# A change to a kernel

A Trainium2 kernel in raw Bass. Each change is traced through the code before it is run; then its result is given, and at the end why.

## The inputs

From the reference program:

~~~python
kernel_name = 'mk_flamingo_gated_d1_seqx_r4_e6a9f2'
~~~

The reference program's inputs, by name, type and shape:

~~~text
x: float32 [4, 512, 256]
ctx_1024: float32 [4, 1024, 256]
g_xattn: float32 [1]
g_ffn: float32 [1]
L0_xattn_cos: float32 [1024, 32]
L0_xattn_sin: float32 [1024, 32]
L0_xattn_ln_lat_g: float32 [256]
L0_xattn_ln_lat_b: float32 [256]
L0_xattn_ln_ctx_g: float32 [256]
L0_xattn_ln_ctx_b: float32 [256]
L0_xattn_Wq: float32 [256, 1024]
L0_xattn_Wkv: float32 [256, 2048]
L0_xattn_Wo: float32 [1024, 256]
L0_xattn_bo: float32 [256]
L0_ffn_w1: float32 [4, 256, 1024]
L0_ffn_b1: float32 [4, 1024]
L0_ffn_w2: float32 [4, 1024, 256]
L0_ffn_b2: float32 [4, 256]
L0_ffn_wr: float32 [256, 4]
L0_ffn_br: float32 [4]
~~~

## The kernel

This version passes the check below. Parts that the changes do not touch are left out, as marked.

~~~python
from contextlib import ExitStack
import concourse.bass as bass
from concourse import mybir
ALU = mybir.AluOpType
ACT = mybir.ActivationFunctionType
F32 = mybir.dt.float32
F32R = mybir.dt.float32r
EPS = 1e-5
CLIP = 11.0
EXP_LOW, EXP_HIGH = 1.6701700790245659e-05, 59874.14171519782
def flamingo_kernel(nc, x, ctx_in, g_xattn, g_ffn, cos, sin, lat_g, lat_b, ctx_g, ctx_b, w_q, w_kv, w_o, b_o,
                    w_1, b_1, w_2, b_2, w_r, b_r, out):
    P = 128
    B, N, D = x.shape
# ... lines 15 to 17 left out
    DH = 2 * HALF
    E, _, HID = w_1.shape
    KT = D // P
    UNITS = INNER // (4 * DH)
    UW = 4 * DH
    ST = S // P
    NT = N // P
# ... lines 25 to 27 left out
    PAIRS = 2 * UNITS
    MT = HID // P
    EARLY = (B - 1) * NT
    TS = 256
    TOKENS = B * N
    JOBS = (2 * TOKENS) // TS + E - 1
    FULL = (2 * EARLY * P) // TS - E + 1
    OPEN = FULL + E
    DONE = (2 * EARLY * P) // TS + E
# ... lines 37 to 39 left out
    with ExitStack() as stack:
# ... lines 41 to 92 left out
        owner = sb("owner", [OPEN], mybir.dt.int32)
        owner2 = sb("owner2", [JOBS - OPEN], mybir.dt.int32)
# ... lines 95 to 123 left out
        f_rank = f_gates[:, 144:208].rearrange("p (t e) -> p t e", e=E)
# ... lines 125 to 143 left out
        r_pos = temp[:, 144:192].rearrange("p (t e) -> p t e", e=E)
# ... lines 145 to 159 left out
        r_cmp = temp[:, 324:324 + EARLY * 2 * E * E].rearrange("p (t e j) -> p t e j", e=E, j=2 * E)
        r_bias = temp[:, 560:560 + E * OPEN * MT].rearrange("p (e k m) -> p e k m", e=E, k=OPEN)
# ... lines 162 to 287 left out
        ld_p = [sem(f"ld_p{i}") for i in range(5)]
        p_high = sem("p_high")
        p_low = sem("p_low")
        h_mm = sem("h_mm")
        h_act = sem("h_act")
        h_high = sem("h_high")
        h_higha = sem("h_higha")
        h_ready = sem("h_ready")
        y_mm = sem("y_mm")
        fin = sem("fin")
        stored = sem("stored")
        def step_no(b, u, s):
            return b * BS + (u * STEPS + s)
        def tile_no(b, t):
            return b * ST + t
        def kv_no(b, u, t):
            return b * BS + (u * ST + t)
        def pair_no(b, p):
            return b * PAIRS + p
        QH = N // 2
        TURN = BS - ST - 6
        NORM, SCALE, LOAD = TURN - 1, TURN - 2, TURN - 4
        L_TURN = TURN + ST
        L_AGG, L_NORM = SCALE - NT - 1, SCALE
        def wait(eng, semaphore, count):
            if count > 0:
                eng.wait_ge(semaphore, count)
        def k_part(u, t, part):
            return kst[:, u % 2, :, part, t * P:(t + 1) * P]
        X_TURN = STEPS
        R_RANK = X_TURN + 3
        SCATTER = 2 * STEPS
        ACT_HIGHS = (1, 2, 3, 5, 7)
# ... lines 321 to 327 stand in the diff
        WO_AT = 4
        PIECES = KT + 2 * E
        RAW_OF = (0, 1, 2, 3, 4, 0, 1, 2, 0, 1)
        def piece_raw(piece):
            i = RAW_OF[piece]
            return (temp, acc[:, 0, :], acc[:, 1, :], wraw[:, 0:1024], wraw[:, 1024:2048])[i]
        def piece_turn(piece):
            return RAW_OF[:piece + 1].count(RAW_OF[piece])
        def piece_of(piece, part):
            if piece < KT:
                return w1_of(0, piece, part)
            at = (piece - KT) * 2048 + part * 1024
            return w2all[:, at:at + 1024]
        def hidden_bank(n):
            return sc[1][:, N:2 * N] if n in (3, 7) else hb[n % 4]
        def w1_of(job, k, part):
            if job % 2 == 0:
                return acts[:, (part * KT + k) * 1024:(part * KT + k + 1) * 1024]
            if part == 0:
                return q_hid[:, 4 * N + k * 1024:4 * N + (k + 1) * 1024]
            return (wq[:].rearrange("p l k n -> p (l k n)"), acts[:, 4 * S + 4 * N:4 * S + 4 * N + 1024])[k]
        def w2_of(e, m, part):
            return w2all[:, bass.ds(e * 4096 + (m // 4 * 2 + part) * 1024 + m % 4 * D, D)]
        def expert_of(job):
            return owner[0:1, job:job + 1] if job < OPEN else owner2[0:1, job - OPEN:job - OPEN + 1]
        def is_direct(b, u):
            return b == B - 1 and u == UNITS - 1
        def den_bank(b, p):
            return kv if b == B - 1 and p == PAIRS - 2 else mi
        def scatter_row(j):
            return rows[:, j - NT, :] if NT <= j < 2 * NT else more[:, j % NT, :]
        def raw_of(job, k):
            if job == 1:
                return wraw[:, k * 1024:(k + 1) * 1024]
            at = (job % 2 * KT + k) * 1024
            return pall[:, at:at + 1024]
# ... lines 364 to 379 left out
        def next_pair(b, p):
            return (b, p + 1) if p + 1 < PAIRS else (b + 1, 0)
        block = stack.enter_context(nc.Block())
        @block.sync
        def _(sp):
# ... lines 385 to 395 left out
            def load_wo(b, u, last):
# ... lines 397 to 400 left out
                for g in range(4):
                    half, h = g // 2, g % 2
                    at = h * DH + half * 32
                    sp.dma_start(w_raw[g * 32:(g + 1) * 32], w_o[u * UW:(u + 1) * UW, :].rearrange("(q p) n -> p q n", p=P)
                                 [at:at + 32]).then_inc(ld_wo, 16)
# ... lines 406 to 459 left out
            def load_piece(piece, e):
                if piece == 0:
                    sp.wait_ge(r_biased, 1)
                if piece == 1:
                    sp.wait_ge(den_ready, B * PAIRS - 2)
# ... lines 465 to 485 left out
            def load_weights(job):
                if job == OPEN:
# ... lines 488 to 491 left out
                elif job == 2:
                    sp.wait_ge(den_ready, B * PAIRS)
                else:
                    sp.wait_ge(w_low, job - 2)
                at = job % 2 * KT * 1024
                raw = wraw[:, 0:KT * 1024] if job == 1 else pall[:, at:at + KT * 1024]
# ... lines 498 to 506 left out
            def load_tokens(n):
# ... lines 508 to 513 left out
                at = r * TOKENS + b * N
                sp.dma_start(y_all[n % 3], ys_d[at:at + N, :].rearrange("(i p) d -> p i d", p=P)).then_inc(ld_y[n % 3], 16)
            def load_last(i):
# ... lines 517 to 519 left out
                at = (B - 1) * N + i * P
                sp.dma_start(rows[:, i, 0:D], ys_d[at:at + P, :]).then_inc(ld_z[i], 16)
# ... lines 522 to 542 left out
            for i in range(0, NT, 2):
                sp.wait_ge(z_took, 2 * i + 2)
                sp.dma_start(out[B - 1][i * P:(i + 1) * P, :], xacc[:, EARLY + i, :]).then_inc(stored, 16)
            sp.wait_ge(stored, 16 * (B - 1 + NT))
        @block.gpsimd
        def _(pool):
# ... lines 549 to 590 left out
            def rows_scale(lo, hi):
                pool.wait_ge(f_kept, hi // NT)
                n = hi - lo
                g.tensor_tensor(f_rs[:, 0, lo:hi], f_mv[:, lo:hi, 1], eps[:, 0:1].to_broadcast([P, n]), ALU.add).then_inc(f_eps, 1)
                pool.wait_ge(f_eps, 1 if lo == 0 else 2)
                g.tensor_tensor(f_rs[:, 1, lo:hi], f_rs[:, 0, lo:hi], mhalf[:, 0:1].to_broadcast([P, n]),
                                ALU.pow).then_inc(f_rstd, 1)
            def scatter(n):
                j, r = (n // 2 + (2 * NT, 0, NT)[n // 8]) % EARLY, n % 2
# ... lines 600 to 610 left out
            def scatter_late(n):
                j, r = EARLY + n // 2, n % 2
# ... lines 613 to 624 left out
            def w1_low(job, chunk):
                k, cols = chunk // 2, slice(chunk % 2 * 512, (chunk % 2 + 1) * 512)
                pool.wait_ge(w_high, (job - 1) * 4 + chunk + 1)
                if job == 1 and chunk == 0:
                    pool.wait_ge(q_mm, B * PAIRS)
# ... lines 630 to 663 left out
                    if 0 <= t - 3 < ST:
                        rotate(0, 0, t - 3)
                    if t == 3:
                        lat_scale(0)
                    if t == 5:
                        wq_low(0, 0)
            def step(b, u, s, last):
                i = u * STEPS + s
                make = not (last and u == UNITS - 1)
                if last:
                    for n in range(*SCATTERS_AT.get(i, (0, 0))):
                        scatter(n)
                if u == 0 and s == STEPS - 1 and not is_first(b, u):
                    loop_scale(b)
                if make:
                    rotate(*next_unit(b, u), s)
                if s == 3 and make:
                    wq_low(*next_unit(b, u))
                if not last and 0 <= i - SCALE < ST:
                    ctx_scale(b + 1, i - SCALE)
                if not last and i == L_NORM - 1:
                    lat_scale(b + 1)
                if s == 0 and not is_first(b, u):
                    wo_low(*((b, u - 1) if u else (b - 1, UNITS - 1)))
                if is_direct(b, u) and s == WO_AT + 1:
                    wo_low(b, u)
                if last and i == STEPS:
                    pool.wait_ge(l_tr, 2 * B)
                    g.memset(blank, 0.0).then_inc(zeroed, 1)
                    rows_scale(0, EARLY)
            attention(before, step)
            for job in range(1, JOBS):
                for chunk in range(4):
# ... lines 697 to 706 stand in the diff
        def _(act):
            a = nc.scalar
            def bcast(v):
                return v.rearrange("(a n) -> a n", a=1).to_broadcast([P, v.shape[0]])
            def k_split(b, u, t):
                act.wait_ge(k_tr, kv_no(b, u, t) + 1)
                a.activation(k_part(u, t, 0), tr[:, 0:UW].rearrange("p (j s) -> p j s", j=2), ACT.Copy).then_inc(k_out, 1)
            def kv_evac(b, u, t):
                act.wait_ge(kv_ready, kv_no(b, u, t) + 1)
                wait(act, rot, kv_no(b, u, t))
                a.activation(k_raw[:], kv[:, 0:UW], ACT.Copy).then_inc(kraw_out, 1)
                a.activation(val[:, u % 2, t, :], kv[:, UW:2 * UW], ACT.Copy).then_inc(kv_out, 1)
            def ctx_affine(b, t, bank, high=True):
                act.wait_ge(c_tr, tile_no(b, t) + 1)
                wait(act, c_ready, tile_no(b, t))
                for dst in ((ctx_t[:, 0, :, t * P:(t + 1) * P], c_aff) if high else (c_aff,)):
                    for k in range(KT):
                        last = a.activation(dst[:, k, :], bank[:, k * P:(k + 1) * P], ACT.Identity,
                                            scale=affine[:, 2, k:k + 1], bias=affine[:, 3, k:k + 1])
                last.then_inc(c_affd, 1)
            def lat_affine(b, hf, bank):
                act.wait_ge(l_tr, b * 2 + hf + 1)
                wait(act, l_ready, b * 2 + hf)
                if hf == 0 and b:
                    act.wait_ge(f_lmm, 2 * b + 1)
                for dst in (lat_t[:, 0, :, hf * QH:(hf + 1) * QH], l_aff):
                    for k in range(KT):
                        last = a.activation(dst[:, k, :], bank[:, k * QH:(k + 1) * QH], ACT.Identity,
                                            scale=affine[:, 0, k:k + 1], bias=affine[:, 1, k:k + 1])
                last.then_inc(l_affd, 1)
            def o_round(b, p):
                act.wait_ge(o_norm, pair_no(b, p) + 1)
                a.activation(o_sp[:, 0, p % 2, :], recip[:], ACT.Copy).then_inc(o_high, 1)
# ... lines 740 to 801 left out
            def step(b, u, s, last):
# ... lines 803 to 813 left out
                if c == 1 and not (is_first(b, u) and s == 1):
                    o_round(*((b, p - 1) if p else (b - 1, PAIRS - 1)))
# ... lines 816 to 826 left out
                if c == 1 and not (last and p == PAIRS - 1):
                    q_round(*next_pair(b, p))
                if i - X_TURN in (0, 1):
                    x_out(b, i - X_TURN, tr[:], 0)
                if last and i == R_RANK + 1:
                    act.wait_ge(f_diff, 1)
                    a.activation(f_tmp[:, 0:EARLY, :], f_logit[:, 0:EARLY, :], ACT.Exp).then_inc(f_exp, 1)
                if is_direct(b, u):
                    for piece in ROUNDS_AT[s]:
                        piece_round(piece)
                    if s == SLOTS_AT:
                        slots_round(0)
            attention(before, step)
            def gelu(n):
                job, m = n // MT, n % MT
                act.wait_ge(h_mm, n + 1)
                h = hidden_bank(n)[:, 0:TS]
                a.activation(h, h, ACT.Gelu, bias=b1k[:, n:n + 1]).then_inc(h_act, 1)
                if m in ACT_HIGHS:
                    act.wait_ge(h_act, n + 1)
                    wait(act, y_mm, n - 3)
                    a.activation(hid_sp[:, n % 4, 0, 0:TS], h, ACT.Identity, bias=ngbk[:, n:n + 1]).then_inc(h_higha, 1)
            def bias_gelu(lo, hi, part):
                act.wait_ge(r_biased, part + 1)
                a.activation(gbk[:, lo:hi], b1k[:, lo:hi], ACT.Gelu).then_inc(gbk_done, 1)
                act.wait_ge(gbk_done, part + 1)
                a.activation(ngbk[:, lo:hi], gbk[:, lo:hi], ACT.Copy, scale=-1.0).then_inc(ngbk_done, 1)
            a.activation(gb[:], b1t[:], ACT.Gelu).then_inc(gb_done, 1)
            bias_gelu(0, OPEN * MT, 0)
            act.wait_ge(ngbk_done, 1)
            for n in range(JOBS * MT):
                job, m = n // MT, n % MT
                if n == OPEN * MT:
                    act.wait_ge(ngbk_done, 2)
                gelu(n)
                if job + 1 < JOBS and m < 4 and (m or job == 0):
# ... lines 863 to 879 stand in the diff
            act.wait_ge(y_took, 2 * (B - 1))
            for i in range(NT):
                at = TOKENS + (B - 1) * N + i * P
                act.dma_start(more[:, i, 0:D], ys_d[at:at + P, :]).then_inc(ld_z[i], 16)
            for i in range(1, NT, 2):
                act.wait_ge(z_took, 2 * i + 2)
                act.dma_start(out[B - 1][i * P:(i + 1) * P, :], xacc[:, EARLY + i, :]).then_inc(stored, 16)
        @block.vector
        def _(dve):
            v = nc.vector
            def ctx_stats(b, t):
                dve.wait_ge(ld_ctx[t % 4], b * (16 * ST // 4) + 16 * (t // 4 + 1))
                v.bn_stats(c_bn[:, t % 4, :], rows[:, t % 4, 0:D]).then_inc(c_st, 1)
            def ctx_aggregate(b, t):
                v.bn_aggr(c_mv[:, t % 4, :], c_bn[:, t % 4, :]).then_inc(c_ag, 1)
            def ctx_norm(b, t):
                dve.wait_ge(c_rstd, tile_no(b, t) + 1)
                v.tensor_scalar(rows[:, t % 4, 0:D], rows[:, t % 4, 0:D], c_mv[:, t % 4, 0:1], c_rs[:, t % 4, 1:2],
                                ALU.subtract, ALU.mult).then_inc(c_norm, 1)
            def ctx_low(b, t):
                dve.wait_ge(c_affd, tile_no(b, t) + 1)
                v.tensor_tensor(ctx_t[:, 1, :, t * P:(t + 1) * P], c_aff[:], ctx_t[:, 0, :, t * P:(t + 1) * P].bitcast(F32),
                                ALU.subtract).then_inc(c_ready, 1)
            def ctx_split(t):
                dve.wait_ge(c_affd, t + 1)
                v.tensor_copy(ctx_t[:, 0, :, t * P:(t + 1) * P], c_aff[:]).then_inc(c_high, 1)
                dve.wait_ge(c_high, t + 1)
                v.tensor_tensor(ctx_t[:, 1, :, t * P:(t + 1) * P], c_aff[:], ctx_t[:, 0, :, t * P:(t + 1) * P].bitcast(F32),
                                ALU.subtract).then_inc(c_ready, 1)
            def k_low(b, u, t):
                dve.wait_ge(k_out, kv_no(b, u, t) + 1)
                v.tensor_tensor(k_part(u, t, 1), tr[:, 0:UW].rearrange("p (j s) -> p j s", j=2),
                                k_part(u, t, 0).bitcast(F32), ALU.subtract).then_inc(k_ready, 1)
# ... lines 913 to 960 left out
            def reciprocals(b, p):
                n = pair_no(b, p) + 1
                dve.wait_ge(den_ready, n)
                v.transpose(recip[:, 0:QH], den_bank(b, p)[:, 0:QH]).then_inc(den_turned, 1)
                dve.wait_ge(den_turned, n)
                for to in range(2):
                    for half in range(2):
                        last = v.reciprocal(rc[to * DH:(to + 1) * DH, half * 8:(half + 1) * 8],
                                            recip[half * DH:(half + 1) * DH, 0:QH:32])
                last.then_inc(rec_small, 1)
                dve.wait_ge(rec_small, n)
                v.transpose(recip[:], rc[:].unsqueeze(2).to_broadcast([P, N // 32, 32])).then_inc(rec_done, 1)
# ... lines 973 to 1018 left out
            def step(b, u, s, last):
# ... lines 1020 to 1023 left out
                last_pair = (b, p - 1) if p else (b - 1, PAIRS - 1)
                has_last = not (is_first(b, u) and s < CH)
                if c == 2 and not (last and p == PAIRS - 1):
# ... lines 1027 to 1073 left out
                if c == 0 and has_last:
                    reciprocals(*last_pair)
# ... lines 1076 to 1098 left out
                if last and i == R_RANK:
                    rank_gates(0, EARLY)
                if last and i == R_RANK + 2:
                    last_gates(0, EARLY)
# ... lines 1103 to 1154 left out
            def late_norm(lo):
                dve.wait_ge(f_rstd, 2)
                dve.wait_ge(scattered[2], 16 * 8)
                for j in range(lo, lo + 2):
                    v.tensor_scalar(scatter_row(j)[:, 0:D], xacc[:, j, :], f_mv[:, j, 0:1], f_rs[:, 1, j:j + 1],
                                    ALU.subtract, ALU.mult).then_inc(f_norm, 1)
            def logits(b, hf):
                dve.wait_ge(f_lmm, 2 * b + hf + 2)
                at = b * NT + 2 * hf
                v.tensor_tensor(f_logits[:, at:at + 2, :], tr[:, UW:UW + 2 * E].rearrange("p (t e) -> p t e", e=E),
                                brb[:].unsqueeze(1).to_broadcast([P, 2, E]), ALU.add).then_inc(f_lout, 1)
            def late_logits():
                dve.wait_ge(f_lmm, 2 * B + 3)
                v.tensor_tensor(f_logit[:, EARLY:, :], mi[:, 0:NT * E].rearrange("p (t e) -> p t e", e=E),
# ... lines 1169 to 1174 left out
            def rank_gates(lo, hi):
                R = hi - lo
                lg, rank, cmp = f_logit[:, lo:hi, :], f_rank[:, lo:hi, :], r_cmp[:, 0:R]
# ... lines 1178 to 1193 left out
            def last_gates(lo, hi):
                R = hi - lo
                rank, gate = f_rank[:, lo:hi, :], f_gate[:, lo:hi, :]
# ... lines 1197 to 1206 left out
            def take_counts():
                dve.wait_ge(r_count, 1)
                v.tensor_copy(r_counts, tr[:, UW:UW + 2 * EARLY * E]).then_inc(r_read, 1)
            def places(slots, rank, R):
                v.scalar_tensor_tensor(r_sel[:, 0, 0:R], rank, 0.0, slots, ALU.is_equal, ALU.mult)
                chain(v.scalar_tensor_tensor(r_sel[:, 1, 0:R], rank, 1.0, slots, ALU.is_equal, ALU.mult))
                chain(v.tensor_reduce(r_slot[:, :, 0:R], r_sel[:, :, 0:R], mybir.AxisListType.X, ALU.add))
            def route_full():
                dve.wait_ge(r_read, 1)
                totals = r_counts[:, EARLY * E:].rearrange("p (t e) -> p e t", e=E)
# ... lines 1217 to 1225 left out
            def route_slots():
                place = r_counts[:, 0:EARLY * E].rearrange("p (t e) -> p t e", e=E)
                def each(v4):
                    return v4.unsqueeze(1).to_broadcast([P, EARLY, E])
                v.scalar_tensor_tensor(r_pos, each(r_base[:, 0:E]), float(TS), place, ALU.mult, ALU.add)
                chain(v.scalar_tensor_tensor(r_fit, each(r_tiles), float(TS), place, ALU.mult, ALU.is_le))
                chain(v.scalar_tensor_tensor(r_fit, r_fit, float(TS), each(r_off), ALU.mult, ALU.mult))
                chain(v.tensor_tensor(r_pos, r_pos, r_fit, ALU.add))
                places(r_pos, f_rank[:, 0:EARLY, :], EARLY)
                v.tensor_copy(route[:, :, 0:EARLY], r_slot[:, :, 0:EARLY]).then_inc(r_routed, 1)
# ... lines 1236 to 1239 left out
            def route_owners():
                behind(r_base[:, 1:E], r_owner)
                chain(v.tensor_scalar(r_dist, index[:, 0:JOBS], r_base[:, E:E + 1], None, ALU.subtract))
                chain(v.tensor_scalar(r_term, r_dist, float(E - 1), float(E - 1), ALU.min, ALU.subtract))
                chain(v.scalar_tensor_tensor(r_term, r_dist, 0.0, r_term, ALU.is_ge, ALU.mult))
                chain(v.tensor_tensor(r_owner, r_owner, r_term, ALU.add))
                v.tensor_copy(owner[:], r_owner[:, 0:OPEN]).then_inc(r_owned, 1)
            def tile_biases(lo, hi):
                K = hi - lo
                held = r_owner[:, lo:hi]
                v.tensor_tensor(mine[:, lo:hi, :], held.unsqueeze(2).to_broadcast([P, K, E]),
                                index[:, 0:E].unsqueeze(1).to_broadcast([P, K, E]), ALU.is_equal).then_inc(mine_out, 1)
                b1e = b1t[:].rearrange("p (e m) -> p e m", e=E)
                for e in range(E):
                    ins = v.scalar_tensor_tensor(r_bias[:, e, 0:K], held.unsqueeze(2).to_broadcast([P, K, MT]), float(e),
                                                 b1e[:, e].unsqueeze(1).to_broadcast([P, K, MT]), ALU.is_equal, ALU.mult)
                chain(ins)
                v.tensor_reduce(b1k[:, lo * MT:hi * MT].rearrange("p (k m) -> p k m", m=MT),
                                r_bias[:, :, 0:K].rearrange("p e k m -> p k m e"),
                                mybir.AxisListType.X, ALU.add).then_inc(r_biased, 1)
            def route_biases():
                dve.wait_ge(slots_clear, 16)
                tile_biases(0, OPEN)
            def late_spill():
                dve.wait_ge(r_count, 2)
                chain(v.tensor_copy(r_counts[:, 0:2 * NT * E], mi[:, 2 * P:2 * P + 2 * NT * E]))
                totals = r_counts[:, NT * E:2 * NT * E].rearrange("p (t e) -> p e t", e=E)
                chain(v.tensor_reduce(r_num, totals, mybir.AxisListType.X, ALU.add))
                chain(v.tensor_tensor(r_num, r_num, r_rem, ALU.add))
                chain(v.tensor_tensor(r_over[:, :, 0:2], r_num.unsqueeze(2).to_broadcast([P, E, 2]),
                                      spans[:, 0:2].unsqueeze(1).to_broadcast([P, E, 2]), ALU.is_gt))
                chain(v.tensor_reduce(r_tiles, r_over[:, :, 0:2], mybir.AxisListType.X, ALU.add))
                chain(v.tensor_tensor(r_prod[:, 0:E], below[:, 0:E], r_tiles.unsqueeze(1).to_broadcast([P, E, E]), ALU.mult))
                chain(v.tensor_reduce(r_sum, r_prod[:, 0:E], mybir.AxisListType.X, ALU.add))
            def late_bases():
                total = r_base[:, E:E + 1]
# ... lines 1276 to 1282 stand in the diff
                    return v4.unsqueeze(1).to_broadcast([P, NT, E])
                chain(v.tensor_tensor(at, each(r_rem), place, ALU.add))
                chain(v.tensor_scalar(fit, at, float(TS), None, ALU.is_ge))
# ... lines 1286 to 1292 stand in the diff
                v.tensor_scalar(r_dist, index[:, 0:JOBS], r_base[:, E:E + 1], None, ALU.subtract)
                chain(v.tensor_scalar(r_term, r_term, float(E - 1), None, ALU.subtract))
                chain(v.scalar_tensor_tensor(r_term, r_dist, float(E), r_term, ALU.is_ge, ALU.mult))
                chain(v.tensor_tensor(r_owner, r_owner, r_term, ALU.add))
                v.tensor_copy(owner2[:], r_owner[:, OPEN:]).then_inc(r_owned, 1)
            def piece_low(piece):
                dve.wait_ge(p_high, piece + 1)
                v.tensor_tensor(piece_of(piece, 1), piece_raw(piece), piece_of(piece, 0).bitcast(F32),
                                ALU.subtract).then_inc(p_low, 1)
            def slots_low(k):
                dve.wait_ge(s_high, k + 1)
                v.tensor_tensor(x_k[:, k % 2, 1], tr[:].rearrange("p (k n) -> p k n", k=KT), x_k[:, k % 2, 0].bitcast(F32),
                                ALU.subtract).then_inc(s_ready, 1)
            def choose(k):
                dve.wait_ge(ld_slot[k % 2], 16 * (k // 2 + 1))
                if k == 0:
                    dve.wait_ge(mine_out, 1)
                if k == OPEN:
                    dve.wait_ge(mine_out, 2)
                meta = x_slots[:, k % 2, :, D:].rearrange("p i (w e) -> p i w e", e=E)
                wants = mine[:, k, :].unsqueeze(1).unsqueeze(1).to_broadcast([P, 2, 2, E])
                v.tensor_tensor(r_pick, meta, wants, ALU.mult).then_inc(chosen, 1)
                dve.wait_ge(chosen, k + 1)
                chain(v.tensor_reduce(sel[:, k % 4], r_pick, mybir.AxisListType.X, ALU.add))
                chain(v.tensor_scalar(target[:, k % 4, :], sel[:, k % 4, :, 1], float(FAR), None, ALU.add))
            attention(before, step)
            def constant(n):
                e, q = n // 4, n % 4
                dve.wait_ge(ld_c[n % 2], 16 * (n // 2 + 1))
                if n == 0:
                    dve.wait_ge(gb_done, 1)
                    dve.wait_ge(o_ready, B * PAIRS)
                for i in range(2):
                    src, c = w2_st[:, n % 2, i], gb[:, e * MT + 2 * q + i:e * MT + 2 * q + i + 1]
                    if n == i == 0:
                        v.tensor_scalar(c_part, src, c, None, ALU.mult).then_inc(c_took, 1)
                    else:
                        dve.wait_ge(c_took, 2 * n + i)
                        v.scalar_tensor_tensor(c_part, src, c, c_part, ALU.mult, ALU.add).then_inc(c_took, 1)
# ... lines 1332 to 1335 left out
            def finish(t):
                dst = xacc[:, t * NT:(t + 1) * NT, :]
                v.tensor_tensor(dst, dst, csum.unsqueeze(1).to_broadcast([P, NT, D]), ALU.add).then_inc(fin, 1)
            def hidden(n):
                dve.wait_ge(h_act, n + 1)
                wait(dve, y_mm, n - 3)
                m = n % MT
                src, dst, c = hidden_bank(n)[:, 0:TS], hid_sp[:, n % 4], gbk[:, n:n + 1]
                if m in ACT_HIGHS:
                    dve.wait_ge(h_higha, n // MT * len(ACT_HIGHS) + ACT_HIGHS.index(m) + 1)
                else:
                    v.tensor_scalar(dst[:, 0, 0:TS], src, c, None, ALU.subtract).then_inc(h_high, 1)
                    own = [q for q in range(MT) if q not in ACT_HIGHS]
                    dve.wait_ge(h_high, n // MT * len(own) + own.index(m) + 1)
                v.scalar_tensor_tensor(dst[:, 1, 0:TS], src, c, dst[:, 0, 0:TS].bitcast(F32),
                                       ALU.subtract, ALU.subtract).then_inc(h_ready, 1)
            def copy_slots(k):
                dve.wait_ge(y_mm, (k + 1) * MT)
                wait(dve, y_done[k % 2], 32 * (k // 2))
                for i in range(2):
                    last = v.tensor_scalar(y_st[:, k % 2, i], yb[k % 2][:, i * D:(i + 1) * D], sel[:, k % 4, i, 0:1], None,
                                           ALU.mult)
                last.then_inc(y_copied, 1)
            def add_tokens(n):
                b = n // 2
                dve.wait_ge(ld_y[n % 3], 16 * (n // 3 + 1))
                dve.wait_ge(fin, B)
                wait(dve, y_took, n)
                dst = xacc[:, b * NT:(b + 1) * NT, :]
                v.tensor_tensor(dst, dst, y_all[n % 3], ALU.add).then_inc(y_took, 1)
            def add_last(i):
                dve.wait_ge(ld_z[i], 16 * 2)
                row = xacc[:, EARLY + i, :]
                for r in range(2):
# ... lines 1370 to 1376 stand in the diff
                if n == OPEN * MT:
# ... lines 1378 to 1385 stand in the diff
                    residual(B - 1, UNITS - 1, 1, pv)
                if m == 2 and job:
                    copy_slots(job - 1)
                if m == 3 and job + 1 < JOBS:
# ... lines 1390 to 1432 stand in the diff
        @block.tensor
        def _(pe):
            mm = nc.tensor.matmul
            def three(dst, lhs, rhs, start, stop, **kw):
                mm(dst, lhs(0), rhs(0), start=start, stop=False, **kw)
                mm(dst, lhs(0), rhs(1), start=False, stop=False, **kw)
                return mm(dst, lhs(1), rhs(0), start=False, stop=stop, **kw)
            def ctx_turn(b, t, bank):
                pe.wait_ge(c_norm, tile_no(b, t) + 1)
                for k in range(KT):
                    last = nc.tensor.transpose(bank[:, k * P:(k + 1) * P], rows[:, t % 4, k * P:(k + 1) * P], ident[:])
                last.then_inc(c_tr, 1)
            def lat_turn(b, hf, bank):
                pe.wait_ge(l_norm, b * NT + 2 * hf + 2)
                for i in range(2):
                    for k in range(KT):
                        last = nc.tensor.transpose(bank[:, k * QH + i * P:k * QH + (i + 1) * P],
                                                   lat_r[:, 2 * hf + i, k * P:(k + 1) * P], ident[:])
                last.then_inc(l_tr, 1)
            def q_make(b, p):
                pe.wait_ge(l_ready, 2 * b + 2)
                pe.wait_ge(wq_ready, b * UNITS + p // 2 + 1)
                for k in range(KT):
                    last = three(mi[:], lambda l: wq[:, l, k, (p % 2) * P:(p % 2 + 1) * P],
                                 lambda l: lat_t[:, l, k, :], k == 0, k == KT - 1)
                last.then_inc(q_mm, 1)
            def kv_make(b, u, t):
                pe.wait_ge(c_ready, tile_no(b, t) + 1)
                wait(pe, rot1, kv_no(b, u, t))
                for k in range(KT):
                    last = three(kv[:].rearrange("p (w n) -> p w n", w=2), lambda l: ctx_t[:, l, k, t * P:(t + 1) * P],
                                 lambda l: wkv[:, l, k, :].rearrange("p (w n) -> p w n", w=2)[:, :, u * UW:(u + 1) * UW],
                                 k == 0, k == KT - 1)
# ... lines 1466 to 1485 left out
            def values(b, u, s):
# ... lines 1487 to 1489 left out
                for i in range(2):
                    pe.wait_ge(clamped[i], step_no(b, u, s) + 1)
                    for g in range(4):
                        half, h = g // 2, g % 2
                        at = (2 * j + h) * DH + half * 32
                        last = mm(pv[g * 32:(g + 1) * 32, :], val[:, u % 2, 2 * c + i, at:at + 32],
                                  prob[:, s % 2, i, h * N:(h + 1) * N], start=c == 0 and i == 0, stop=c == CH - 1 and i == 1)
                last.then_inc(pv_done, 1)
            def denominators(b, p):
                for i in range(2):
                    pe.wait_ge(summed[i], (pair_no(b, p) + 1) * 3)
                    for g in range(4):
                        half, h = g // 2, g % 2
                        at = h * N + half * QH
                        last = mm(mi[g * 32:(g + 1) * 32, 0:QH], ones[:, 0:32], acc[:, i, at:at + QH],
                                  start=i == 0, stop=i == 1)
                last.then_inc(den_ready, 1)
            def direct(b, u, s):
                c, p = s % CH, u * 2 + s // CH
                if c == 0:
                    pe.wait_ge(den_turned, pair_no(b, p))
                    if p == PAIRS - 2:
                        pe.wait_ge(rot1, B * BS)
                for i in range(2):
                    for g in range(4):
                        half, h = g // 2, g % 2
                        at = h * N + half * QH
                        last = mm(den_bank(b, p)[g * 32:(g + 1) * 32, 0:QH], ones[:, 0:32], prob[:, s % 2, i, at:at + QH],
# ... lines 1518 to 1541 left out
            def count_slots():
                pe.wait_ge(r_masked, 1)
                pe.wait_ge(const2, 3)
                at = UW + EARLY * E
                mm(tr[:, UW:at], tri[:], r_mask, start=True, stop=False)
                for t in range(EARLY - 1):
                    left = EARLY - 1 - t
                    mm(tr[:, UW + (t + 1) * E:at].rearrange("p (t e) -> p t e", e=E), ones[:],
                       r_mask[:, t:t + 1, :].to_broadcast([P, left, E]), start=False, stop=t == EARLY - 2)
                mm(tr[:, at:at + EARLY * E], ones[:], r_mask, start=True, stop=True).then_inc(r_count, 1)
            def late_counts():
                pe.wait_ge(r_masked, 2)
                at, end = 2 * P, 2 * P + NT * E
                mask = r_mask[:, 0:NT]
                mm(mi[:, at:end], tri[:], mask, start=True, stop=False)
                for t in range(NT - 1):
                    left = NT - 1 - t
                    mm(mi[:, at + (t + 1) * E:end].rearrange("p (t e) -> p t e", e=E), ones[:],
                       mask[:, t:t + 1, :].to_broadcast([P, left, E]), start=False, stop=t == NT - 2)
                mm(mi[:, end:end + NT * E], ones[:], mask, start=True, stop=True).then_inc(r_count, 1)
            def router(b, hf, bank, raw, at):
                pe.wait_ge(f_raw, 2 * b + hf + 1)
                for i in range(2):
                    for k in range(KT):
                        last = mm(bank[:, (at + i) * E:(at + i + 1) * E], xt_raw[raw][:, k, i * P:(i + 1) * P], wrt[:, k, :],
# ... lines 1567 to 1586 left out
            def step(b, u, s, last):
# ... lines 1588 to 1611 left out
                if c == 0 and not (is_first(b, u) and s == 0):
                    pe.wait_ge(q_ready, pair_no(b, p) + 1)
                    wait(pe, wo_out, (b * UNITS + u) * 2 - (2 if s == 0 else 0))
                    if not (is_direct(b, u) and s == CH):
                        denominators(*((b, p - 1) if p else (b - 1, PAIRS - 1)))
# ... lines 1617 to 1620 left out
                if c == 1 and not (last and p == PAIRS - 1):
# ... lines 1622 to 1644 left out
            def hidden(n):
# ... lines 1646 to 1650 left out
                if n == 0:
                    pe.wait_ge(p_low, KT)
                    pe.wait_ge(den_turned, B * PAIRS - 1)
# ... lines 1654 to 1659 left out
                for k in range(KT):
                    last = three(hidden_bank(n)[:, 0:TS], lambda l: w1_of(job, k, l)[:, m * P:(m + 1) * P],
                                 lambda l: x_k[:, job % 2, l, k, :], k == 0, k == KT - 1)
                last.then_inc(h_mm, 1)
            expert = [None]
            def outputs(n):
                job, m = n // MT, n % MT
                pe.wait_ge(h_ready, n + 1)
                if n == 0:
                    pe.wait_ge(p_low, PIECES)
                if m == 0:
                    wait(pe, y_copied, job - 1)
                    if job in (0, OPEN):
                        pe.wait_ge(r_owned, 1 + job // OPEN)
                    expert[0] = pe.value_load(expert_of(job), min_val=0, max_val=E - 1)
                for i in range(2):
                    last = three(yb[job % 2][:, i * D:(i + 1) * D], lambda l: hid_sp[:, n % 4, l, i * P:(i + 1) * P],
                                 lambda l: w2_of(expert[0], m, l), m == 0 and i == 0, m == MT - 1 and i == 1,
                                 skip_group_check=True)
                last.then_inc(y_mm, 1)
            def constants():
                pe.wait_ge(c_took, 2 * E * NT)
                pe.wait_ge(ld_b2, 16)
                mm(mi[:, 0:D], ones[:], c_part, start=True, stop=False)
                mm(mi[:, 0:D], ones[0:E, :], b2_rows, start=False, stop=True).then_inc(cs_mm, 1)
            attention(before, step)
            hidden(0)
            values(B - 1, UNITS - 1, STEPS - 1)
            direct(B - 1, UNITS - 1, STEPS - 1)
            hidden(1)
            hidden(2)
            for n in range(JOBS * MT):
                job, m = n // MT, n % MT
                outputs(n)
# ... lines 1694 to 1717 stand in the diff
                    constants()
INPUTS = ["x", "ctx_1024", "g_xattn", "g_ffn", "L0_xattn_cos", "L0_xattn_sin", "L0_xattn_ln_lat_g", "L0_xattn_ln_lat_b",
          "L0_xattn_ln_ctx_g", "L0_xattn_ln_ctx_b", "L0_xattn_Wq", "L0_xattn_Wkv", "L0_xattn_Wo", "L0_xattn_bo",
          "L0_ffn_w1", "L0_ffn_b1", "L0_ffn_w2", "L0_ffn_b2", "L0_ffn_wr", "L0_ffn_br"]
def kernel(**inputs):
    import numpy as np
    import concourse.bacc as bacc
    from concourse.bass_utils import run_bass_kernel_spmd
    nc = bacc.Bacc("TRN2", target_bir_lowering=False, num_devices=1)
    arrays, args = {}, []
    for name in INPUTS:
        value = np.ascontiguousarray(inputs[name])
        arrays[f"in_{name}"] = value
        args.append(nc.dram_tensor(f"in_{name}", value.shape, mybir.dt.from_np(value.dtype), kind="ExternalInput").ap())
    shape = inputs["x"].shape
    args.append(nc.dram_tensor("out", shape, F32, kind="ExternalOutput").ap())
    flamingo_kernel(nc, *args)
    return run_bass_kernel_spmd(nc, [arrays], core_ids=[0]).results[0]["out"]
~~~

## The check

Each version is built for the chip and then run in the instruction-level simulator with its race detector on. The run must end, and the outputs must be finite and agree with the reference within bounds. A version can fail by a data race, a semaphore race, a deadlock, NaN or inf, wrong values, a read of memory that it has not written, or a refusal by the build. The simulator fills memory that was never written with NaN and refuses most reads of bytes that still belong to an earlier tile.

## Change 1, to the kernel above

~~~diff
--- before.py
+++ after.py
@@ -321,7 +321,7 @@
         SCATTERS_AT = {SCATTER + 1 + k: (2 * k, 2 * k + 2) for k in range(7)}
         SCATTERS_AT.update({3 * STEPS: (14, 18), 3 * STEPS + 1: (18, 21), 3 * STEPS + 2: (21, 24)})
         LATE_SCATTERS = {6: (0, 3), 7: (3, 6), 8: (6, 8)}
-        LATE = 2
+        LATE_RANK = 3
         LOADS_AT = ((1, 2), (3, 4), (5,), (6, 7), (), (8,), (9,), ())
         ROUNDS_AT = ((0,), (1, 2), (3, 4), (5,), (6,), (7,), (8,), (9,))
         SLOTS_AT = 5
@@ -697,10 +697,10 @@
                     w1_low(job, chunk)
                 for n in range(*LATE_SCATTERS.get(job, (0, 0))):
                     scatter_late(n)
+                if job == 2:
+                    rows_scale(EARLY, B * NT)
                 if job > 1:
                     scatter_y(job - 2)
-                if job == LATE:
-                    rows_scale(EARLY, B * NT)
             scatter_y(JOBS - 2)
             scatter_y(JOBS - 1)
         @block.scalar
@@ -863,17 +863,17 @@
                     w1_round(job + 1, m)
                 if job + 2 < JOBS and m == 7:
                     w1_round(job + 2, 0)
-                if n == 0:
+                if n == 2:
                     o_round(B - 1, PAIRS - 1)
                 if job + 1 < JOBS and m == 3:
                     slots_round(job + 1)
-                if job == LATE + 1 and m == 7:
+                if job == LATE_RANK - 1 and m == 6:
                     x_out(B, 0, tr[:], 0)
                     x_out(B, 1, mi[:], 1)
-                if job == LATE + 2 and m == 7:
+                if job == LATE_RANK and m == 6:
                     act.wait_ge(f_diff, 2)
                     a.activation(f_tmp[:, EARLY:, :], f_logit[:, EARLY:, :], ACT.Exp).then_inc(f_exp, 1)
-                if job == LATE + 6 and m == 6:
+                if job == LATE_RANK + 5 and m == 6:
                     bias_gelu(OPEN * MT, JOBS * MT, 1)
             act.wait_ge(y_done[0], 32 * ((JOBS + 1) // 2))
             act.wait_ge(y_done[1], 32 * (JOBS // 2))
@@ -1276,7 +1276,7 @@
                 v.tensor_scalar(r_open, index[:, 0:E], total, None, ALU.add)
                 chain(v.tensor_scalar(r_base2, r_sum, total, float(E), ALU.add, ALU.add))
                 chain(v.scalar_tensor_tensor(r_off, r_base2, -1.0, r_open, ALU.add, ALU.subtract))
-            def late_slots():
+            def late_places():
                 place = r_counts[:, 0:NT * E].rearrange("p (t e) -> p t e", e=E)
                 at, fit = r_pos[:, 0:NT], r_fit[:, 0:NT]
                 def each(v4):
@@ -1286,7 +1286,8 @@
                 v.scalar_tensor_tensor(at, each(r_open), float(TS), at, ALU.mult, ALU.add)
                 chain(v.scalar_tensor_tensor(fit, fit, float(TS), each(r_off), ALU.mult, ALU.mult))
                 chain(v.tensor_tensor(at, at, fit, ALU.add))
-                places(at, f_rank[:, EARLY:, :], NT)
+            def late_slots():
+                places(r_pos[:, 0:NT], f_rank[:, EARLY:, :], NT)
                 v.tensor_copy(route[:, :, EARLY:], r_slot[:, :, 0:NT]).then_inc(r_routed, 1)
             def late_owners():
                 behind(r_base2[:, 1:E], r_term)
@@ -1370,7 +1371,6 @@
                     wait(dve, z_took, 2 * i + r)
                     v.tensor_tensor(row, row, (rows, more)[r][:, i, 0:D], ALU.add).then_inc(z_took, 1)
             piece_low(PIECES - 1)
-            reciprocals(B - 1, PAIRS - 1)
             dve.wait_ge(gbk_done, 1)
             for n in range(JOBS * MT):
                 job, m = n // MT, n % MT
@@ -1378,8 +1378,10 @@
                     dve.wait_ge(gbk_done, 2)
                 hidden(n)
                 if n == 0:
+                    reciprocals(B - 1, PAIRS - 1)
+                if n == 1:
                     normalise(B - 1, PAIRS - 1)
-                if n == 1:
+                if n == 2:
                     o_low(B - 1, PAIRS - 1)
                 if n == 4:
                     residual(B - 1, UNITS - 1, 0)
@@ -1390,43 +1392,49 @@
                     slots_low(job + 1)
                 if m == 4 and job + 1 < JOBS:
                     choose(job + 1)
-                if job == 1 and m in (4, 5):
+                if job == 0 and m in (6, 7):
                     dve.wait_ge(wo_out, B * UNITS * 2)
-                    for t in range(2 * m - 8, 2 * m - 6):
+                    for t in range(2 * m - 12, 2 * m - 10):
                         rows_stats(EARLY + t, t)
-                if job == 1 and m == 6:
+                if job == 1 and m == 0:
                     dve.wait_ge(f_stat, B * NT)
                     for t in range(NT):
                         rows_aggregate(t)
                     rows_keep(B - 1)
-                if job == LATE and m in (5, 6):
-                    late_norm(EARLY + 2 * (m - 5))
-                if job == LATE + 2:
-                    if m == 2:
+                if job == 1 and m in (6, 7):
+                    late_norm(EARLY + 2 * (m - 6))
+                if job == LATE_RANK:
+                    if m == 0:
                         late_logits()
-                    if m == 3:
+                    if m == 1:
                         rank_gates(EARLY, B * NT)
-                if job == LATE + 3:
-                    if m == 0:
+                    if m == 7:
+                        late_spill()
+                if job == LATE_RANK + 1:
+                    if m == 1:
+                        late_bases()
+                    if m == 5:
+                        late_places()
+                    if m == 6:
                         last_gates(EARLY, B * NT)
+                    if m == 7:
+                        late_slots()
                         records(EARLY)
-                    if m == 1:
-                        late_spill()
-                    if m == 3:
-                        late_bases()
-                        late_slots()
-                    if m == 6:
+                if job == LATE_RANK + 2:
+                    if m == 5:
                         late_owners()
-                if job == LATE + 4 and m == 6:
-                    tile_biases(OPEN, JOBS)
-                if 6 <= job < 14 and m in (0, 6):
-                    constant(2 * (job - 6) + m // 6)
+                    if m == 7:
+                        tile_biases(OPEN, JOBS)
+                if 6 <= job < 14 and m in (5, 6):
+                    constant(2 * (job - 6) + m - 5)
                 if job == 14 and m == 7:
                     constant_sum()
-                if job in (15, 16) and m in (1, 5):
-                    finish(2 * (job - 15) + m // 5)
-                if job in (17, 18) and m in (1, 3, 5):
-                    add_tokens(3 * (job - 17) + m // 2)
+                if job in (15, 16) and m in (5, 7):
+                    finish(2 * (job - 15) + m // 7)
+                if job == 17 and m in (5, 7):
+                    add_tokens(m // 7)
+                if job == 18 and m % 2:
+                    add_tokens(2 + m // 2)
             copy_slots(JOBS - 1)
             for i in range(NT):
                 add_last(i)
@@ -1694,24 +1702,24 @@
                 if n + 3 < JOBS * MT:
                     hidden(n + 3)
                 if job + 1 < JOBS and m == 0:
-                    if job == LATE + 2:
+                    if job == LATE_RANK:
                         pe.wait_ge(f_raw, 2 * B + 1)
                     pe.wait_ge(s_ready, job + 1)
                     slots_turn(job + 1)
                 if n == 2:
                     project(B - 1, UNITS - 1, 0)
                     project(B - 1, UNITS - 1, 1, pv)
-                if job == LATE + 1 and m == 4:
+                if job == LATE_RANK - 1 and m == 5:
                     pe.wait_ge(s_ready, job + 2)
                     pe.wait_ge(f_norm, (B + 1) * NT)
                     pe.wait_ge(wo_out, B * UNITS * 2)
                     x_turn(0, tr)
                     x_turn(1, mi)
-                if job == LATE + 1 and m == 7:
+                if job == LATE_RANK - 1 and m == 7:
                     pe.wait_ge(f_raw, 2 * B + 2)
                     router(B, 0, mi, 0, 0)
                     router(B, 1, mi, 1, 2)
-                if job == LATE + 2 and m == 4:
+                if job == LATE_RANK and m == 4:
                     pe.wait_ge(f_lout, 2 * B + 2)
                     late_counts()
                 if job == 14 and m == 4:
~~~

### Trace

1. The hunks in order.
   - `LATE = 2` becomes `LATE_RANK = 3`.
   - Pool: `rows_scale(EARLY, B * NT)` goes before `scatter_y(0)` in job 2 (f_rs, f_eps, f_rstd).
   - ACT: the last `o_round` moves from n 0 to n 2. The late `x_out` moves from job 3 m 7 to job 2 m 6, and the Exp from job 4 m 7 to job 3 m 6. `bias_gelu` stays at job 8 m 6.
   - DVE: `late_slots` is split into `late_places` and `late_slots`.
   - DVE: `reciprocals` goes behind `hidden(0)`, `normalise` to n 1, `o_low` to n 2.
   - DVE: stats, aggregate, norm, logits, ranks, counts, places, owners and biases come earlier; constants, `finish` and `add_tokens` get new slots.
   - PE: `x_turn` moves to job 2 m 5, `router` to job 2 m 7, `late_counts` to job 3 m 4 (tr, mi).

2. Sizes. `SCATTERS_AT` ends at 24 and each of EARLY rows has two scatters, so EARLY is 12, and with `NT` 4, B is 4. `constant` uses `e = n // 4` up to n 15, so E is 4. Eight m values per job give MT 8. JOBS is 16 + 3 = 19, FULL 9, OPEN 13. Old names: every printed use of `LATE` as a value is replaced in the diff; `LATE_SCATTERS` keeps its own definition.

3. Tail of attention. Does moving `reciprocals` close a cycle? DVE `hidden(0)` needs `h_act` 1, from ACT `gelu(0)`, from PE `hidden(0)`. PE issues that before `values` and `direct`, and its printed waits are `p_low, KT` and `den_turned, B * PAIRS - 1`, the latter of the previous pair. Then `reciprocals` needs `den_ready` B·PAIRS, from the following `direct`. `normalise` comes after DVE `hidden(1)`, which needs only PE `hidden(1)`. ACT `gelu(2)` runs, then `o_round` waits `o_norm`. DVE `hidden(2)` needs `h_higha` from `gelu(2)`, which precedes `o_round`; then `o_low` follows. PE `project` stands after `outputs(2)`, which needs `h_ready` 3, given before `o_low`. The chain runs forward. Lines 1654 to 1659 of PE `hidden` are left out; no printed wait there asks for `o_ready`.

4. Is `recip` safe? `reciprocals` and `normalise` remain in the same order on DVE, `o_round` reads after `o_norm`, and `o_low` comes later still. Between them only `hidden(1)` and `hidden(2)` are added, which write hid_sp. The `mi` denominators are read by `v.transpose` before `o_norm`, so before `project`, whose left-out waits follow `o_low`.

5. Stats. At job 0 m 6 `range(0, 2)`, at m 7 `range(2, 4)`: t is 0 to 3. Their rows of xacc come from both `residual` calls at n 4 on DVE, and `wait_ge(wo_out, B * UNITS * 2)` precedes the reads. At job 1 m 0 `f_stat` 16 is waited before aggregate and keep, so `f_kept` reaches 4 by then.

6. Does `late_norm` at job 1 m 6 deadlock with Pool, which gives `f_rstd` 2 only in job 2? Pool first runs `w1_low(2, 0..3)`, needing `w_high` 5 to 8. ACT makes chunk 0 at job 0 m 7 and chunks 1 to 3 at job 1 m 1 to 3. `gelu(11)` needs PE `hidden(11)`, issued after `outputs(8)`, which needs DVE `hidden(8)`. DVE is by then stopped only at n 14, so all of this can finish. `load_weights(2)` waits `den_ready` B·PAIRS, met long before. `rows_scale` itself needs `f_kept` 4, from n 8. Placing it before `scatter_y(0)` only removes a dependence on the y path.

7. What does `late_norm` overwrite? For j 12 to 15, `scatter_row` gives `more[:, 0..3]`. The last early users of these are n 16 to 23: j = n//2 + 4, modulo 12, gives 0 to 3. `scattered[2]` at 16·8 covers those eight scatters by their full counts, so no source row is still being read.

8. Transposes. PE at job 2 m 5 waits `s_ready` 4, so `slots_low(3)` (DVE job 2 m 3) has finished with tr; `f_norm` and `wo_out` carry the old totals. DVE gave the norms at n 14 and 15, earlier than n 21. ACT's `x_out` at n 22 follows. `slots_turn(4)` at job 3 m 0 waits `f_raw` 2B+1, so tr is not overwritten early; `router` waits 2B+2 before writing mi. Does ACT block PE? `x_out` needs the turns after `outputs(21)`, which needs `hidden(21)` on DVE and `gelu(21)`, both before n 22. No cycle. Aliases of xt_raw are in lines left out.

9. Routing on mi. DVE `late_logits` at n 24 waits `f_lmm` 2B+3 from PE at n 23; PE needs `h_ready` 24, given by DVE `hidden(23)`. `rank_gates` follows at n 25 on DVE. PE `late_counts` at n 28 waits `f_lout` 2B+2 and `r_masked` 2, so DVE's read of mi is complete before the matmul touches that bank. `late_spill` at n 31 waits `r_count` 2 before its copy, and PE has passed n 28 with `h_ready` 29. The PSUM rule in the Trainium skill, that two engines must not touch one bank and quadrant at once, is kept by these waits.

10. The split. `late_bases` at job 4 m 1, `late_places` m 5, `last_gates` m 6, `late_slots` m 7. The Exp of ACT at n 30 waits `f_diff` 2 from n 25; `last_gates` at n 38 is well behind. `at` is finished by a `chain` call, which elsewhere stands after the op whose result the next one reads, so `places` in another m still sees it. `r_pos[:, 0:NT]` is the same slice. The skill's warning that DVE issue alone does not make a read after write safe is answered by `chain`.

11. Could `choose(5)` at job 4 m 4 or `last_gates` overwrite r_open, r_off, r_counts, r_pos? `r_pos` is temp columns 144 to 191. `f_rank` lies in `f_gates`, as a separate view; the homes of r_pick, r_open and `last_gates` scratch are left out. `r_rem`, `r_base` and `r_owner` survive many `choose` calls in any version. `hidden`, `copy_slots` and `slots_low` name no r_ view. The question stays unproven, without a printed collision.

12. Owners at job 5 m 5, biases m 7: before job 6's first constant, so b1k and `owner2` are ready before their uses at job 13. `choose(13)` at job 12 waits `mine_out` 2. `bias_gelu` at job 8 waits `r_biased` 2, met in job 5. Late scatters on Pool in job 6 come after routes from job 4.

13. Counts at the end. Constants: 2·(job − 6) + m − 5 gives 0 to 15, 32 increments of `c_took`, which PE awaits at job 14. `finish`: jobs 15 and 16 give 0, 1, 2, 3, so `fin` reaches 4. `add_tokens`: job 17 gives 0 and 1, job 18 with m 1, 3, 5, 7 gives 2 to 5; six as ACT's `y_took` wait requires. The SP loop that loads constants is left out; its odd constants were already at m 6, and only the even ones move later within a job.

14. Weighing. Every printed wait is met by an increment lying earlier in the cross-engine order, and the index ranges remain complete. The riskiest new access is `late_norm` in job 1 with `x_turn` in job 2; `scattered[2]` at 128, `f_norm` and `s_ready` 4 close it. The remaining risk lies in unseen aliases of temp and xt_raw and in unseen SP waits. The forecast is a pass.

Verdict before the run: it passes the check (chance of passing: 75 in 100).

### Result

The version passed the check. It also gave the right result on a Trainium2 chip.

## Why change 1 passed

A near version deadlocked:

~~~text
DeadlockException: Deadlock detected!
simulate(): machine quiescent with 13 timeline(s) still parked — deadlock:
  Core 0: PE waits for ACT, ACT waits for PE.
  Core 0: PE is stuck at I-15756 (EventSemaphore, just before kernel.py:1547): f_raw (Sem225) is 8 and must be >= 9. ACT I-4116 (Activation, kernel.py:766) would add 1, but comes 7 instructions after I-4103, where ACT is stuck; 1 more instruction would add to it.
  Core 0: ACT is stuck at I-4103 (Activation, kernel.py:769): s_tr (Sem188) is 3 and must be >= 4. PE I-15760 (Matmult, kernel.py:1547) would add 1, but comes 4 instructions after I-15756, where PE is stuck; 15 more instructions would add to it.
[cut]
~~~

From that version to this one:

~~~diff
--- before.py
+++ after.py
@@ -1703,5 +1703,5 @@
                     hidden(n + 3)
                 if job + 1 < JOBS and m == 0:
-                    if job == LATE_RANK - 1:
+                    if job == LATE_RANK:
                         pe.wait_ge(f_raw, 2 * B + 1)
                     pe.wait_ge(s_ready, job + 1)
~~~

The easiest place to break is the guard ahead of `slots_turn(job + 1)` on PE. `pe.wait_ge(f_raw, 2 * B + 1)` asks for 9, with B equal to 4. It must stand only where PE has already issued the `x_turn` calls whose results ACT reads in `x_out(B, 0, tr[:], 0)`.

Here `x_turn` runs at job 2, m 5 and ACT's `x_out` at job 2, m 6. The guard `if job == LATE_RANK:` acts at job 3, m 0. ACT's `slots_round(3)`, at job 2, m 3, is by then served by PE's `slots_turn(3)` from job 2, m 0. So tr goes to `slots_turn(4)` only after the late read, and no cycle forms.

The near version had `LATE_RANK - 1`, which put the wait before `slots_turn(3)`. The message shows PE stuck at I-15756 with f_raw 8 where 9 is needed, and ACT stuck at I-4103 with s_tr 3 where 4 is needed. PE I-15760, behind PE's own wait, would supply that s_tr; ACT I-4116, behind ACT's wait, would supply f_raw. They are likely `slots_turn(3)` and `x_out`, and the ACT wait likely that of `slots_round(3)`, whose body is left out. The rule comes from the code's in-order streams and the message: two engines may not each be stuck on work that the other issues behind the wait where it is stuck.

The trace in hindsight. The forecast was right. Step 8 decided it: it placed the f_raw wait before `slots_turn(4)` and found no ACT–PE cycle, though it did not name `slots_round(3)`.

Step 3 is false in "needs only PE `hidden(1)`": that DVE call waits for `h_act` 2 and `h_higha` 1, both from ACT `gelu(1)`. Step 6 is false in "only removes a dependence on the y path": `scatter_y(0)` now also stands behind `f_kept` 4 and `f_eps` 2. Neither makes a cycle.

Steps 8, 9, 10 and 11 rested partly on left-out lines: xt_raw, f_lout and r_masked, `chain`, and the homes of r_ scratch. The passing run shows no fault from these on its schedule.

To carry over. When a late block moves by whole jobs, check that each PE wait guarding a shared bank still stands after PE's own issue of the work that lets ACT raise that semaphore, and that ACT's earlier waits are served before it.
